# A change to a kernel

A Trainium2 kernel in raw Bass. Each change is traced through the code before it is run; then its result is given, and at the end why.

## The inputs

The reference program's inputs, by name, type and shape:

~~~text
dense_ctx: float32 [512, 16]
ids: int32 [512, 39]
tbl_0: float32 [1000, 16]
tbl_1: float32 [1000, 16]
tbl_2: float32 [1250, 16]
tbl_3: float32 [1000, 16]
tbl_4: float32 [1000, 16]
tbl_5: float32 [125000, 16]
tbl_6: float32 [125000, 16]
tbl_7: float32 [1000, 16]
tbl_8: float32 [1000, 16]
tbl_9: float32 [125000, 16]
tbl_10: float32 [12500, 16]
tbl_11: float32 [125000, 16]
tbl_12: float32 [1250, 16]
tbl_13: float32 [1000, 16]
tbl_14: float32 [12500, 16]
tbl_15: float32 [1000, 16]
tbl_16: float32 [1250, 16]
tbl_17: float32 [125000, 16]
tbl_18: float32 [12500, 16]
tbl_19: float32 [125000, 16]
tbl_20: float32 [1000, 16]
tbl_21: float32 [1000, 16]
tbl_22: float32 [1000, 16]
tbl_23: float32 [1000, 16]
tbl_24: float32 [1000, 16]
tbl_25: float32 [1000, 16]
tbl_26: float32 [1000, 16]
tbl_27: float32 [125000, 16]
tbl_28: float32 [1000, 16]
tbl_29: float32 [12500, 16]
tbl_30: float32 [1250, 16]
tbl_31: float32 [1000, 16]
tbl_32: float32 [125000, 16]
tbl_33: float32 [1000, 16]
tbl_34: float32 [1250, 16]
tbl_35: float32 [125000, 16]
tbl_36: float32 [12500, 16]
tbl_37: float32 [1250, 16]
tbl_38: float32 [1250, 16]
W_top1: float32 [208, 512]
b_top1: float32 [512]
W_top2: float32 [512, 256]
b_top2: float32 [256]
W_top3: float32 [256, 1]
L0_rec_W0: float32 [1521, 128]
L0_rec_W1: float32 [2496, 128]
~~~

## The kernel

This version passes the check below.

~~~python
from contextlib import ExitStack
import numpy as np
import concourse.bass as bass
from concourse import mybir
ALU = mybir.AluOpType
ACT = mybir.ActivationFunctionType
F32 = mybir.dt.float32
I32 = mybir.dt.int32
AX_X = mybir.AxisListType.X
P = 128
F = 39
D = 16
B = 512
NF1 = 64
L = 128
NC = 512
SIZES = [18] + [32] * 15 + [14]
CH = len(SIZES)
FIRST = [sum(SIZES[:c]) for c in range(CH)]
WIDTHS = [D * size for size in SIZES]
PARTS = 3
PICKED = 4
GATHERS = [6, 11, 11, 11] + [10] * 12 + [5]
IDS = sum(GATHERS)
IDS_AT = [sum(GATHERS[:c]) for c in range(CH)]
TAIL_P = PARTS * F
TAIL_F = 4
TAIL_ROWS = 10
TAIL_END = TAIL_P + TAIL_ROWS
FR = TAIL_F * TAIL_ROWS
DIGITS = "0123456789abcdefghijklmnopqrstuvwxyzABCD"
BLOCKS = (
    "fil1ua259Bh4qznxm6eDs7gv0ko8y3bAtdpwrcjCu0ts1b2768z3xBow4enlq5AgkC9drivjapfcDhmy"
    "6450rzw1Cbl2dhkoq3sBxu7iv8njAaD9epmycftgy0Azs1djg2nu3p45wmf6eq7Ccvit9DrlxakbBho8"
    "3021hlu4D5n6fvtBre8wm9Akiasdy7bqjxpocgCzc9613Cx2yeBsj4f5ziptA7lorvuh8makwq0bngDd"
    "0qprjc284d3yDwxe5vostl6Bg7kzn9fuAa1ibmCh9807qhjf3Agp4yx5slC2d6ow1tzaeuvrkbDBcinm"
    "0mondDv2zb3eglAhr5y76juCtws8i4f9Bqaxpkc10hige147aqAw2Bx3tmrosk6Dj8Cfpbn9ylvzduc5"
    "0ljkB1qntAc537p4vdmfgrz629xhs8iaDoCbueywyB1v52mquo3idkz7rDf6txg89Cahn0pblwjcsAe4"
    "df0exb851wsrn27ktC4uA6ph39ozjyBmagilqcvDvx0who1ruagkf2n34b9A5tjDeqiy6sB7pdCm8zlc"
    "0abclsp1mgej2iyAvC3n4oxf9u5kB6wht7zqdD8rh1ekq2topB836a04iArCn5dxDy7mjvgu9wlfszbc"
)
POS = 5
REST = POS - 1
HALF = P // 2
V = 8
HB = NF1 // (P // V)
PAIRS0 = [[(0, 1), (0, 2)], [(1, 2), (1, 3)], [(3, 0), (3, 2)]]
U0 = len(PAIRS0) + 1
U1 = POS * HB // 2
TILES0 = 2 * U0 - 1
TILES1 = POS * HB
L0_AT = [5, 0] + [3] * (CH - 3)
AHEAD = 4
ES = 3
WARM_UP = 11
RING = 4
XS = 2
H1, H2 = 512, 256
M1, M2 = H1 // P, H2 // P
DENSE = 16
LATE = FIRST[CH - 1]
COLS = [(0, LATE), (LATE, B)]
H1_AT, H2_AT, Y_AT, H1_DIRECT_AT = 4, 6, 8, 9
def tower(nc, ids, table_starts, x_index, x_row, h_row, row_key, dense_t, table, w0a, w0b, w1, wt1, b1, wt2, b2, wt3, out):
    with ExitStack() as ctx:
        def sb(name, shape, dt=F32):
            return ctx.enter_context(nc.sbuf_tensor(name, shape, dt))
        def bank(name):
            return ctx.enter_context(nc.psum_tensor(name, [P, NC], F32))
        def sem(name):
            return ctx.enter_context(nc.semaphore(name))
        ids_sb = sb("ids_sb", [P, IDS], I32)
        starts_sb = sb("starts_sb", [P, IDS], I32)
        rows_sb = sb("rows_sb", [P, IDS], I32)
        index_sb = sb("index_sb", [P, POS], I32)
        x_row_sb = sb("x_row_sb", [P, POS, P])
        h_row_sb = sb("h_row_sb", [P, HB, P])
        key_sb = sb("key_sb", [P, PARTS + 1])
        pick_x = sb("pick_x", [P, PARTS, POS, P])
        pick_h = sb("pick_h", [P, HB, P])
        zeros = sb("zeros", [P, NC])
        w0_ij = sb("w0_ij", [P, TILES0, L])
        w0_ji = sb("w0_ji", [P, TILES0, L])
        w0_sum = sb("w0_sum", [P, TILES0, L])
        w1_sb = sb("w1_sb", [P, TILES1, L])
        wt1_a = sb("wt1_a", [P, H1])
        wt1_b = sb("wt1_b", [P, H1])
        wt2_sb = sb("wt2_sb", [P, M1, H2])
        wt3_sb = sb("wt3_sb", [P, M2])
        b1_sb = sb("b1_sb", [P, M1])
        b2_sb = sb("b2_sb", [P, M2])
        e = sb("e", [P, ES, max(GATHERS) * D])
        x_pair = [nc.dram_tensor(f"x_pair{m}", [FR, sum(WIDTHS[2 * m:2 * m + 2])], F32, kind="Internal").ap()
                  if 2 * m >= PICKED else None for m in range((CH + 1) // 2)]
        x = sb("x", [P, XS, POS, 2 * NC])
        h_direct = sb("h_direct", [P, 2, NC])
        h = sb("h", [P, 2, HB, NC])
        prod = sb("prod", [P, RING, 2, NC])
        cur1 = sb("cur1", [P, 2, NC])
        zin_a = sb("zin_a", [P, B])
        zin_b = sb("zin_b", [P, B])
        h1_sb = sb("h1_sb", [P, M1, B])
        h2_sb = sb("h2_sb", [P, M2, B])
        y_sb = sb("y_sb", [1, B])
        acc0 = [bank(f"acc0_{n}") for n in range(2)]
        acc1 = [bank(f"acc1_{n}") for n in range(2)]
        h1_ps = [bank(f"h1_ps{n}") for n in range(M1)]
        h2_ps = acc0
        y_ps = acc1[CH % 2]
        warm_ps = acc1[0]
        h0_ps = h1_ps
        x_ps = [h1_ps + [acc1[1]], [acc1[1], acc0[1]] + h1_ps[:3], h1_ps[3:] + h1_ps[:3] + h1_ps[3:]]
        x_ps.append(x_ps[2])
        ids_in = sem("ids_in")
        index_in = sem("index_in")
        w0_in = sem("w0_in")
        w1_in = sem("w1_in")
        mlp_in = sem("mlp_in")
        rows_ready = sem("rows_ready")
        picks_in = sem("picks_in")
        picks_ready = sem("picks_ready")
        x_mm = [sem(f"x_mm{c}") for c in range(PICKED)]
        x_ready = [sem(f"x_ready{c}") for c in range(PICKED)]
        h0_mm = sem("h0_mm")
        h0_ready = sem("h0_ready")
        zeroed = sem("zeroed")
        gathered = [sem(f"gathered{s}") for s in range(ES)]
        x_stored = [sem(f"x_stored{s}") for s in range(ES)]
        x_in = [[sem(f"x_in{s}_{a}") for a in range(POS)] for s in range(XS)]
        h_in = [[sem(f"h_in{s}_{q}") for q in range(HB // 2)] for s in range(2)]
        w0_ready = sem("w0_ready")
        prod_ready = sem("prod_ready")
        contracted = sem("contracted")
        h_ready = sem("h_ready")
        cur1_ready = sem("cur1_ready")
        direct_summed = sem("direct_summed")
        cur1_summed = sem("cur1_summed")
        h1_mm = sem("h1_mm")
        h1_ready = sem("h1_ready")
        h2_mm = sem("h2_mm")
        h2_ready = sem("h2_ready")
        y_mm = sem("y_mm")
        y_ready = sem("y_ready")
        stored = sem("stored")
        block = ctx.enter_context(nc.Block())
        def unit0(c, k):
            return k if c == 0 else U0 + (c - 1) * (U0 + U1) + L0_AT[c - 1] + k
        def unit1(c, k):
            return U0 + c * (U0 + U1) + k + (U0 if c + 1 < CH and k >= L0_AT[c] else 0)
        def pair_at(c):
            return WIDTHS[c - 1] if c % 2 else 0
        def x_at(c):
            return x[:, c // 2 % XS, :, pair_at(c):pair_at(c) + WIDTHS[c]]
        def has_tail(c):
            return PARTS * GATHERS[c] < SIZES[c]
        def gathered_of(c):
            return 16 * sum(GATHERS[c % ES:c + 1:ES])
        def stored_of(c):
            return 16 * sum(PARTS + (2 if has_tail(n) else 0) for n in range(c % ES, c + 1, ES) if n >= PICKED)
        def loaded_of(m):
            return 16 * (m // XS)
        def spread_of(c):
            return H_IN * (c // 2 + c % 2)
        H_IN = 16 * 2
        MLP_IN = 8 * 16
        @block.sync
        def _(sp):
            sp.dma_start(ids_sb[:, :], ids).then_inc(ids_in, 16)
            sp.dma_start(index_sb[:, :], x_index).then_inc(index_in, 16)
            sp.dma_start(x_row_sb[:, :, :], x_row.broadcast_to([P, POS, P])).then_inc(picks_in, 16)
            sp.dma_start(key_sb[:, :], row_key).then_inc(picks_in, 16)
            sp.dma_start(h_row_sb[:, :, :], h_row.broadcast_to([P, HB, P])).then_inc(picks_in, 16)
            sp.dma_start(w1_sb[:, :, :], w1).then_inc(w1_in, 16)
            for c in range(PICKED, CH):
                sp.wait_ge(gathered[c % ES], gathered_of(c))
                rows = x_pair[c // 2][:, pair_at(c):pair_at(c) + WIDTHS[c]]
                for r in range(PARTS):
                    first = r * GATHERS[c] * D
                    width = min(GATHERS[c] * D, WIDTHS[c] - first)
                    sp.dma_start(rows[0:F, first:first + width],
                                 e[r * F:(r + 1) * F, c % ES, 0:width]).then_inc(x_stored[c % ES], 16)
                for n in range(2 if has_tail(c) else 0):
                    first = (PARTS * GATHERS[c] + n) * D
                    at = n * TAIL_F * D
                    sp.dma_start(
                        rows[:, first:first + D].rearrange("(j k) d -> j k d", k=TAIL_F),
                        e[TAIL_P:TAIL_END, c % ES, at:at + TAIL_F * D].rearrange("j (k d) -> j k d", d=D),
                    ).then_inc(x_stored[c % ES], 16)
            sp.wait_ge(y_ready, len(COLS))
            sp.dma_start(out, y_sb[:, :]).then_inc(stored, 16)
            sp.wait_ge(stored, 16)
        @block.gpsimd
        def _(pool):
            def gather(c, first, end):
                if c >= ES and first == 0:
                    if c - ES < PICKED:
                        pool.wait_ge(x_mm[c - ES], POS)
                    else:
                        pool.wait_ge(x_stored[c % ES], stored_of(c - ES))
                for k in range(first, end):
                    at_k = IDS_AT[c] + k
                    pool.indirect_dma_start(
                        out=e[:, c % ES, k * D:(k + 1) * D], out_offset=None, in_=table,
                        in_offset=bass.IndirectOffsetOnAxis(ap=rows_sb[:, at_k:at_k + 1], axis=0),
                    ).then_inc(gathered[c % ES], 16)
            def load_pair(m):
                chunks = range(2 * m, min(2 * m + 2, CH))
                for c in chunks:
                    pool.wait_ge(x_stored[c % ES], stored_of(c))
                pool.wait_ge(prod_ready, unit1(2 * (m - XS) + 1, U1 - 1) + 1)
                for a in range(POS):
                    pool.indirect_dma_start(
                        out=x[:, m % XS, a, 0:sum(WIDTHS[c] for c in chunks)], out_offset=None,
                        in_=x_pair[m][0:F, :],
                        in_offset=bass.IndirectOffsetOnAxis(ap=index_sb[:, a:a + 1], axis=0),
                    ).then_inc(x_in[m % XS][a], 16)
            pool.wait_ge(ids_in, 32)
            for n, cols in enumerate((slice(0, GATHERS[0]), slice(GATHERS[0], IDS))):
                nc.gpsimd.tensor_tensor(rows_sb[:, cols], ids_sb[:, cols], starts_sb[:, cols],
                                        ALU.add).then_inc(rows_ready, 1)
                pool.wait_ge(rows_ready, n + 1)
                if n == 0:
                    gather(0, 0, GATHERS[0])
            for c in range(1, PICKED + 2):
                gather(c, 0, GATHERS[c])
            gather(PICKED + 2, 0, AHEAD)
            pool.wait_ge(index_in, 16)
            for m in range(PICKED // 2, (CH + 1) // 2):
                load_pair(m)
                for c in (2 * m + 2, 2 * m + 3):
                    if c < CH:
                        gather(c, AHEAD if c % 2 == 0 else 0, GATHERS[c])
                if 2 * m + 4 < CH:
                    gather(2 * m + 4, 0, AHEAD)
        @block.tensor
        def _(pe):
            def contract0(c, k):
                if k == 0 and c >= 2:
                    pe.wait_ge(h_ready, c - 1)
                u = unit0(c, k)
                pe.wait_ge(prod_ready, u + 1)
                for n in range(2 if k < U0 - 1 else 1):
                    t = 2 * k + n
                    ins = nc.tensor.matmul(acc0[c % 2][:, 0:WIDTHS[c]], w0_sum[:, t, :],
                                           prod[:, u % RING, n, 0:WIDTHS[c]],
                                           start=(t == 0), stop=(t == TILES0 - 1))
                ins.then_inc(contracted, 1)
            def contract1(c, k):
                if k == 0 and c >= 2:
                    pe.wait_ge(cur1_ready, c - 1)
                u = unit1(c, k)
                pe.wait_ge(prod_ready, u + 1)
                for n in range(2):
                    t = 2 * k + n
                    ins = nc.tensor.matmul(acc1[c % 2][:, 0:WIDTHS[c]], w1_sb[:, t, :],
                                           prod[:, u % RING, n, 0:WIDTHS[c]],
                                           start=(t == 0), stop=(t == TILES1 - 1))
                ins.then_inc(contracted, 1)
            def mlp_h1(part, half):
                lo, hi = COLS[part]
                last = CH if part else CH - 1
                pe.wait_ge(cur1_summed if half else direct_summed, last)
                for m in range(M1):
                    cols = slice(m * P, (m + 1) * P)
                    w, z = ((wt1_a, zin_a), (wt1_b, zin_b))[half]
                    ins = nc.tensor.matmul(h1_ps[m][:, lo:hi], w[:, cols], z[:, lo:hi],
                                           start=(half == 0), stop=(half == 1))
                    if half:
                        ins.then_inc(h1_mm, 1)
            def mlp_h2(part):
                lo, hi = COLS[part]
                for k in range(M1):
                    pe.wait_ge(h1_ready, part * M1 + k + 1)
                    for m in range(M2):
                        ins = nc.tensor.matmul(h2_ps[m][:, lo:hi], wt2_sb[:, k, m * P:(m + 1) * P],
                                               h1_sb[:, k, lo:hi], start=(k == 0), stop=(k == M1 - 1))
                        if k == M1 - 1:
                            ins.then_inc(h2_mm, 1)
            def mlp_y(part):
                lo, hi = COLS[part]
                for m in range(M2):
                    pe.wait_ge(h2_ready, part * M2 + m + 1)
                    ins = nc.tensor.matmul(y_ps[0:1, lo:hi], wt3_sb[:, m:m + 1], h2_sb[:, m, lo:hi],
                                           start=(m == 0), stop=(m == M2 - 1))
                ins.then_inc(y_mm, 1)
            def pick(c):
                pe.wait_ge(gathered[c % ES], gathered_of(c))
                for a in range(POS):
                    if c == 1 and a >= 2:
                        pe.wait_ge(h0_ready, a - 1)
                    if c >= 2 and a == 0:
                        pe.wait_ge(x_ready[c - 1], POS)
                    if c >= 2 and a == POS - 1:
                        pe.wait_ge(x_ready[c], 1)
                    for r in range(PARTS):
                        first = r * GATHERS[c] * D
                        width = min(GATHERS[c] * D, WIDTHS[c] - first)
                        ins = nc.tensor.matmul(x_ps[c][a][:, first:first + width], pick_x[:, r, a, :],
                                               e[:, c % ES, 0:width], start=True, stop=True)
                    ins.then_inc(x_mm[c], 1)
            pe.wait_ge(zeroed, 1)
            for n in range(WARM_UP):
                nc.tensor.matmul(warm_ps[:, :], zeros[:, 0:P], zeros[:, :], start=True, stop=True)
            pe.wait_ge(picks_ready, PARTS + 1)
            pick(0)
            pe.wait_ge(w0_ready, 1)
            for k in range(U0):
                contract0(0, k)
            pe.wait_ge(x_ready[0], POS)
            pe.wait_ge(h_ready, 1)
            for b in range(HB):
                nc.tensor.matmul(h0_ps[b][:, 0:WIDTHS[0]], pick_h[:, b, :], h_direct[:, 0, 0:WIDTHS[0]],
                                 start=True, stop=True).then_inc(h0_mm, 1)
            pe.wait_ge(w1_in, 16)
            for c in range(CH):
                if c == 2:
                    pick(3)
                for k in range(U1):
                    if c + 1 < CH and k == L0_AT[c]:
                        if c < 2:
                            pick(c + 1)
                            pe.wait_ge(x_ready[c + 1], POS)
                        for k0 in range(U0):
                            contract0(c + 1, k0)
                    contract1(c, k)
                    if c == CH - 1:
                        if k == H1_AT:
                            pe.wait_ge(mlp_in, MLP_IN)
                            mlp_h1(0, 0)
                            mlp_h1(0, 1)
                        if k == H2_AT:
                            pe.wait_ge(h_ready, CH)
                            mlp_h2(0)
                        if k == Y_AT:
                            pe.wait_ge(cur1_ready, CH - 1)
                            mlp_y(0)
                        if k == H1_DIRECT_AT:
                            pe.wait_ge(h1_ready, M1)
                            mlp_h1(1, 0)
            mlp_h1(1, 1)
            pe.wait_ge(h2_ready, M2)
            mlp_h2(1)
            pe.wait_ge(y_ready, 1)
            mlp_y(1)
        @block.scalar
        def _(act):
            act.dma_start(starts_sb[:, :], table_starts).then_inc(ids_in, 16)
            act.dma_start(w0_ij[:, :, :], w0a).then_inc(w0_in, 16)
            act.dma_start(w0_ji[:, :, :], w0b).then_inc(w0_in, 16)
            act.wait_ge(zeroed, 3)
            act.dma_start(wt1_a[0:DENSE, :], wt1[NF1 + L:, :]).then_inc(mlp_in, 16)
            act.dma_start(wt1_a[NF1:P, :], wt1[0:NF1, :]).then_inc(mlp_in, 16)
            act.dma_start(wt1_b[:, :], wt1[NF1:NF1 + L, :]).then_inc(mlp_in, 16)
            act.dma_start(zin_a[0:DENSE, :], dense_t).then_inc(mlp_in, 16)
            act.dma_start(wt2_sb[:, :, :], wt2.rearrange("(m p) n -> p m n", p=P)).then_inc(mlp_in, 16)
            act.dma_start(wt3_sb[:, :], wt3).then_inc(mlp_in, 16)
            act.dma_start(b1_sb[:, :], b1).then_inc(mlp_in, 16)
            act.dma_start(b2_sb[:, :], b2).then_inc(mlp_in, 16)
            def take_h(c):
                act.wait_ge(contracted, unit0(c, U0 - 1) + 1)
                if c >= 2:
                    act.wait_ge(direct_summed, c - 1)
                    if c == 2:
                        act.wait_ge(h0_mm, HB)
                    else:
                        for q in range(HB // 2):
                            act.wait_ge(h_in[c % 2][q], spread_of(c - 2))
                nc.scalar.activation(h_direct[:, c % 2, 0:WIDTHS[c]], acc0[c % 2][:, 0:WIDTHS[c]], ACT.Relu
                                     ).then_inc(h_ready, 1)
                act.wait_ge(h_ready, c + 1)
                if c == 0:
                    for b in range(HB):
                        act.wait_ge(h0_mm, b + 1)
                        nc.scalar.activation(h[:, 0, b, 0:WIDTHS[0]], h0_ps[b][:, 0:WIDTHS[0]], ACT.Copy
                                             ).then_inc(h0_ready, 1)
                    return
                if c >= 2:
                    act.wait_ge(prod_ready, unit1(c - 2, U1 - 1) + 1)
                for b in range(HB):
                    rows = h_direct[b * P // V:(b + 1) * P // V, c % 2, 0:WIDTHS[c]]
                    act.dma_start(h[:, c % 2, b, 0:WIDTHS[c]],
                                  rows.unsqueeze(1).broadcast_to([P // V, V, WIDTHS[c]])
                                  ).then_inc(h_in[c % 2][b // 2], 16)
            def take_cur1(c):
                act.wait_ge(contracted, unit1(c, U1 - 1) + 1)
                if c >= 2:
                    act.wait_ge(cur1_summed, c - 1)
                nc.scalar.activation(cur1[:, c % 2, 0:WIDTHS[c]], acc1[c % 2][:, 0:WIDTHS[c]], ACT.Relu
                                     ).then_inc(cur1_ready, 1)
            def mlp(part):
                lo, hi = COLS[part]
                for m in range(M1):
                    act.wait_ge(h1_mm, part * M1 + m + 1)
                    nc.scalar.activation(h1_sb[:, m, lo:hi], h1_ps[m][:, lo:hi], ACT.Relu,
                                         bias=b1_sb[:, m:m + 1]).then_inc(h1_ready, 1)
                for m in range(M2):
                    act.wait_ge(h2_mm, part * M2 + m + 1)
                    nc.scalar.activation(h2_sb[:, m, lo:hi], h2_ps[m][:, lo:hi], ACT.Relu,
                                         bias=b2_sb[:, m:m + 1]).then_inc(h2_ready, 1)
                act.wait_ge(y_mm, part + 1)
                nc.scalar.activation(y_sb[:, lo:hi], y_ps[0:1, lo:hi], ACT.Copy).then_inc(y_ready, 1)
            def take_x(c):
                for a in range(POS):
                    act.wait_ge(x_mm[c], a + 1)
                    nc.scalar.activation(x_at(c)[:, a, :], x_ps[c][a][:, 0:WIDTHS[c]], ACT.Copy
                                         ).then_inc(x_ready[c], 1)
            take_x(0)
            take_h(0)
            for c in range(CH):
                if c + 1 < CH:
                    if c + 1 < PICKED:
                        take_x(c + 1)
                    take_h(c + 1)
                else:
                    act.wait_ge(mlp_in, MLP_IN)
                    mlp(0)
                take_cur1(c)
            mlp(1)
        @block.vector
        def _(dve):
            def room(u):
                if u >= RING:
                    dve.wait_ge(contracted, u - RING + 1)
            def product0(c, k):
                for a in ((0, 1, 2), (3,), (), (REST,))[k]:
                    if c < PICKED:
                        dve.wait_ge(x_ready[c], a + 1)
                    elif c % 2 == 0:
                        dve.wait_ge(x_in[c // 2 % XS][a], loaded_of(c // 2))
                u = unit0(c, k)
                room(u)
                if k < U0 - 1:
                    (own, first), (_, second) = PAIRS0[k]
                    others = x_at(c)[:, first:second + 1:second - first, :]
                    nc.vector.tensor_tensor(
                        prod[:, u % RING, :, 0:WIDTHS[c]],
                        x_at(c)[:, own, :].unsqueeze(1).broadcast_to([P, 2, WIDTHS[c]]), others,
                        ALU.mult).then_inc(prod_ready, 1)
                else:
                    rest = x_at(c)[:, REST, :]
                    nc.vector.tensor_tensor(prod[0:HALF, u % RING, 0, 0:WIDTHS[c]], rest[0:HALF, :],
                                            rest[0:HALF, :], ALU.mult)
                    nc.vector.tensor_tensor(prod[HALF:P, u % RING, 0, 0:WIDTHS[c]], x_at(c)[HALF:P, 0, :],
                                            rest[HALF:P, :], ALU.mult).then_inc(prod_ready, 1)
            def product1(c, k):
                q, a = divmod(k, POS)
                if a == 0 and c == 0:
                    dve.wait_ge(h0_ready, 2 * q + 2)
                elif a == 0:
                    dve.wait_ge(h_in[c % 2][q], spread_of(c))
                u = unit1(c, k)
                room(u)
                nc.vector.tensor_tensor(
                    prod[:, u % RING, :, 0:WIDTHS[c]],
                    x_at(c)[:, a, :].unsqueeze(1).broadcast_to([P, 2, WIDTHS[c]]),
                    h[:, c % 2, 2 * q:2 * q + 2, 0:WIDTHS[c]], ALU.mult).then_inc(prod_ready, 1)
            def sum_direct(c):
                dve.wait_ge(h_ready, c + 1)
                nc.vector.tensor_reduce(zin_a[NF1:P, FIRST[c]:FIRST[c] + SIZES[c]],
                                        h_direct[NF1:P, c % 2, 0:WIDTHS[c]].rearrange("p (b d) -> p b d", d=D),
                                        AX_X, ALU.add).then_inc(direct_summed, 1)
            def sum_cur1(c):
                dve.wait_ge(cur1_ready, c + 1)
                nc.vector.tensor_reduce(zin_b[:, FIRST[c]:FIRST[c] + SIZES[c]],
                                        cur1[:, c % 2, 0:WIDTHS[c]].rearrange("p (b d) -> p b d", d=D),
                                        AX_X, ALU.add).then_inc(cur1_summed, 1)
            nc.vector.memset(zeros[:, :], 0.0).then_inc(zeroed, 1)
            nc.vector.memset(wt1_a[:, :], 0.0).then_inc(zeroed, 1)
            nc.vector.memset(zin_a[:, :], 0.0).then_inc(zeroed, 1)
            dve.wait_ge(picks_in, 48)
            for n in range(PARTS):
                nc.vector.tensor_scalar(pick_x[:, n, :, :], x_row_sb[:, :, :], key_sb[:, n:n + 1], None,
                                        ALU.is_equal).then_inc(picks_ready, 1)
            nc.vector.tensor_scalar(pick_h[:, :, :], h_row_sb[:, :, :], key_sb[:, PARTS:], None,
                                    ALU.is_equal).then_inc(picks_ready, 1)
            dve.wait_ge(w0_in, 32)
            nc.vector.tensor_tensor(w0_sum[:, :, :], w0_ij[:, :, :], w0_ji[:, :, :],
                                    ALU.add).then_inc(w0_ready, 1)
            for k in range(U0):
                product0(0, k)
            for c in range(CH):
                for k in range(U1):
                    if c + 1 < CH and k == L0_AT[c]:
                        for k0 in range(U0):
                            product0(c + 1, k0)
                    product1(c, k)
                    if k == 1:
                        if c == 0:
                            dve.wait_ge(mlp_in, MLP_IN)
                        sum_direct(c)
                    if k == 3 and c > 0:
                        sum_cur1(c - 1)
            sum_cur1(CH - 1)
def blocks():
    return np.array([DIGITS.index(s) for s in BLOCKS]).reshape(P, POS)
def layer0_rows(rows):
    ij = np.full((P, TILES0), F * F)
    ji = np.full((P, TILES0), F * F)
    pairs = [[pair] * P for pair in sum(PAIRS0, [])] + [[(REST, REST)] * HALF + [(0, REST)] * HALF]
    taken = set()
    for t in range(TILES0):
        for p in range(P):
            a, b = pairs[t][p]
            i, j = rows[p, a], rows[p, b]
            if max(i, j) < F and frozenset((i, j)) not in taken:
                taken.add(frozenset((i, j)))
                ij[p, t] = i * F + j
                ji[p, t] = j * F + i if i != j else F * F
    assert len(taken) == F * (F + 1) // 2
    return ij, ji
def layer1_rows(rows):
    p = np.arange(P)
    at = np.full((P, TILES1), F * NF1)
    for t in range(TILES1):
        q, a, n = t // (2 * POS), t % (2 * POS) // 2, t % 2
        i, j = rows[:, a], (2 * q + n) * (P // V) + p // V
        at[:, t] = np.where(i < F, i * NF1 + j, F * NF1)
    assert len(set(at[at < F * NF1])) == F * NF1 == (at < F * NF1).sum()
    return at
def by_gather(a):
    columns = []
    for c in range(CH):
        size, gathers = SIZES[c], GATHERS[c]
        of_chunk = a[FIRST[c]:FIRST[c] + size]
        out = np.zeros((P, gathers), a.dtype)
        for r in range(PARTS):
            samples = of_chunk[r * gathers:(r + 1) * gathers]
            out[r * F:(r + 1) * F, :len(samples)] = samples.T
        for n, sample in enumerate(of_chunk[PARTS * gathers:]):
            last = np.zeros(FR, a.dtype)
            last[:F] = sample
            out[TAIL_P:TAIL_END, n * TAIL_F:(n + 1) * TAIL_F] = last.reshape(TAIL_ROWS, TAIL_F)
        columns.append(out)
    return np.concatenate(columns, 1)
def row_keys():
    key = np.full((P, PARTS + 1), -1)
    for r in range(PARTS):
        key[r * F:(r + 1) * F, r] = np.arange(F)
    key[:, PARTS] = np.arange(P)
    return key.astype(np.float32)
def with_zero_row(w):
    return np.concatenate([w, np.zeros((1, w.shape[1]), w.dtype)])
def kernel(**inputs):
    import concourse.bacc as bacc
    from concourse.bass_utils import run_bass_kernel_spmd
    a = {k: np.ascontiguousarray(v) for k, v in inputs.items()}
    rows = blocks()
    w0 = with_zero_row(a["L0_rec_W0"])
    ij, ji = layer0_rows(rows)
    tables = [a[f"tbl_{f}"] for f in range(F)]
    starts = np.cumsum([0] + [len(t) for t in tables[:-1]]).astype(np.int32)
    arrays = {
        "ids": by_gather(a["ids"]),
        "table_starts": by_gather(np.broadcast_to(starts, (B, F))),
        "x_index": np.where(rows < F, rows, 0).astype(np.int32),
        "x_row": np.where(rows < F, rows, 0).T.astype(np.float32)[None],
        "h_row": (np.arange(HB)[:, None] * (P // V) + np.arange(P) // V).astype(np.float32)[None],
        "row_key": row_keys(),
        "dense_t": np.ascontiguousarray(a["dense_ctx"].T),
        "table": np.concatenate(tables),
        "w0a": w0[ij],
        "w0b": w0[ji],
        "w1": with_zero_row(a["L0_rec_W1"])[layer1_rows(rows)],
        "wt1": a["W_top1"],
        "b1": np.ascontiguousarray(a["b_top1"].reshape(M1, P).T),
        "wt2": a["W_top2"],
        "b2": np.ascontiguousarray(a["b_top2"].reshape(M2, P).T),
        "wt3": np.ascontiguousarray(a["W_top3"].reshape(M2, P).T),
    }
    nc = bacc.Bacc("TRN2", target_bir_lowering=False, num_devices=1)
    t = {k: nc.dram_tensor(k, v.shape, mybir.dt.from_np(v.dtype), kind="ExternalInput").ap()
         for k, v in arrays.items()}
    out = nc.dram_tensor("y", (1, B), F32, kind="ExternalOutput").ap()
    tower(nc, t["ids"], t["table_starts"], t["x_index"], t["x_row"], t["h_row"],
          t["row_key"], t["dense_t"], t["table"],
          t["w0a"], t["w0b"], t["w1"], t["wt1"], t["b1"], t["wt2"], t["b2"], t["wt3"], out)
    r = run_bass_kernel_spmd(nc, [arrays], core_ids=[0])
    return r.results[0]["y"].reshape(B, 1)
~~~

## The check

Each version is built for the chip and then run in the instruction-level simulator with its race detector on. The run must end, and the outputs must be finite and agree with the reference within bounds. A version can fail by a data race, a semaphore race, a deadlock, NaN or inf, wrong values, a read of memory that it has not written, or a refusal by the build. The simulator fills memory that was never written with NaN and refuses most reads of bytes that still belong to an earlier tile.

## Change 1, to the kernel above

~~~diff
--- before.py
+++ after.py
@@ -49,7 +49,8 @@
 U1 = POS * HB // 2
 TILES0 = 2 * U0 - 1
 TILES1 = POS * HB
-L0_AT = [5, 0] + [3] * (CH - 3)
+L0_AT = [5, 0] + [1] * (CH - 3)
+HALVES = [(0, P // 2), (P // 2, P)]
 AHEAD = 4
 ES = 3
 WARM_UP = 11
@@ -102,15 +103,16 @@
         h1_sb = sb("h1_sb", [P, M1, B])
         h2_sb = sb("h2_sb", [P, M2, B])
         y_sb = sb("y_sb", [1, B])
-        acc0 = [bank(f"acc0_{n}") for n in range(2)]
-        acc1 = [bank(f"acc1_{n}") for n in range(2)]
-        h1_ps = [bank(f"h1_ps{n}") for n in range(M1)]
+        acc0 = [bank(f"acc0_{half}") for half in range(2)]
+        acc1 = [[bank(f"acc1_{n}_{half}") for half in range(2)] for n in range(2)]
+        spare = [bank(f"spare{n}") for n in range(2)]
+        h1_ps = spare + acc1[CH % 2]
         h2_ps = acc0
-        y_ps = acc1[CH % 2]
-        warm_ps = acc1[0]
-        h0_ps = h1_ps
-        x_ps = [h1_ps + [acc1[1]], [acc1[1], acc0[1]] + h1_ps[:3], h1_ps[3:] + h1_ps[:3] + h1_ps[3:]]
-        x_ps.append(x_ps[2])
+        y_ps = acc0[0]
+        warm_ps = acc1[0][1]
+        h0_ps = acc1[1] + spare
+        x_ps = [acc1[1] + spare + acc1[0][:1], acc0 + acc1[1] + spare[:1], spare[::-1] + acc1[1] + spare[1:],
+                spare + acc1[0] + spare[:1]]
         ids_in = sem("ids_in")
         index_in = sem("index_in")
         w0_in = sem("w0_in")
@@ -131,6 +133,10 @@
         w0_ready = sem("w0_ready")
         prod_ready = sem("prod_ready")
         contracted = sem("contracted")
+        h_copied = sem("h_copied")
+        cur1_copied = sem("cur1_copied")
+        h_added = sem("h_added")
+        cur1_added = sem("cur1_added")
         h_ready = sem("h_ready")
         cur1_ready = sem("cur1_ready")
         direct_summed = sem("direct_summed")
@@ -235,26 +241,28 @@
         @block.tensor
         def _(pe):
             def contract0(c, k):
-                if k == 0 and c >= 2:
-                    pe.wait_ge(h_ready, c - 1)
+                if k == 0 and c >= 1:
+                    pe.wait_ge(h_added, c)
                 u = unit0(c, k)
                 pe.wait_ge(prod_ready, u + 1)
                 for n in range(2 if k < U0 - 1 else 1):
                     t = 2 * k + n
-                    ins = nc.tensor.matmul(acc0[c % 2][:, 0:WIDTHS[c]], w0_sum[:, t, :],
-                                           prod[:, u % RING, n, 0:WIDTHS[c]],
-                                           start=(t == 0), stop=(t == TILES0 - 1))
+                    for half, (lo, hi) in enumerate(HALVES):
+                        ins = nc.tensor.matmul(acc0[half][:, 0:WIDTHS[c]], w0_sum[lo:hi, t, :],
+                                               prod[lo:hi, u % RING, n, 0:WIDTHS[c]],
+                                               start=(t == 0), stop=(t == TILES0 - 1))
                 ins.then_inc(contracted, 1)
             def contract1(c, k):
                 if k == 0 and c >= 2:
-                    pe.wait_ge(cur1_ready, c - 1)
+                    pe.wait_ge(cur1_added, c - 1)
                 u = unit1(c, k)
                 pe.wait_ge(prod_ready, u + 1)
                 for n in range(2):
                     t = 2 * k + n
-                    ins = nc.tensor.matmul(acc1[c % 2][:, 0:WIDTHS[c]], w1_sb[:, t, :],
-                                           prod[:, u % RING, n, 0:WIDTHS[c]],
-                                           start=(t == 0), stop=(t == TILES1 - 1))
+                    for half, (lo, hi) in enumerate(HALVES):
+                        ins = nc.tensor.matmul(acc1[c % 2][half][:, 0:WIDTHS[c]], w1_sb[lo:hi, t, :],
+                                               prod[lo:hi, u % RING, n, 0:WIDTHS[c]],
+                                               start=(t == 0), stop=(t == TILES1 - 1))
                 ins.then_inc(contracted, 1)
             def mlp_h1(part, half):
                 lo, hi = COLS[part]
@@ -314,7 +322,9 @@
             pe.wait_ge(w1_in, 16)
             for c in range(CH):
                 if c == 2:
+                    pe.wait_ge(cur1_added, 1)
                     pick(3)
+                    pe.wait_ge(x_ready[3], 4)
                 for k in range(U1):
                     if c + 1 < CH and k == L0_AT[c]:
                         if c < 2:
@@ -326,21 +336,21 @@
                     if c == CH - 1:
                         if k == H1_AT:
                             pe.wait_ge(mlp_in, MLP_IN)
+                            pe.wait_ge(cur1_added, CH - 1)
                             mlp_h1(0, 0)
                             mlp_h1(0, 1)
                         if k == H2_AT:
-                            pe.wait_ge(h_ready, CH)
+                            pe.wait_ge(h_added, CH)
                             mlp_h2(0)
                         if k == Y_AT:
-                            pe.wait_ge(cur1_ready, CH - 1)
                             mlp_y(0)
                         if k == H1_DIRECT_AT:
                             pe.wait_ge(h1_ready, M1)
                             mlp_h1(1, 0)
             mlp_h1(1, 1)
             pe.wait_ge(h2_ready, M2)
+            pe.wait_ge(y_ready, 1)
             mlp_h2(1)
-            pe.wait_ge(y_ready, 1)
             mlp_y(1)
         @block.scalar
         def _(act):
@@ -360,12 +370,15 @@
                 act.wait_ge(contracted, unit0(c, U0 - 1) + 1)
                 if c >= 2:
                     act.wait_ge(direct_summed, c - 1)
-                    if c == 2:
-                        act.wait_ge(h0_mm, HB)
-                    else:
-                        for q in range(HB // 2):
-                            act.wait_ge(h_in[c % 2][q], spread_of(c - 2))
-                nc.scalar.activation(h_direct[:, c % 2, 0:WIDTHS[c]], acc0[c % 2][:, 0:WIDTHS[c]], ACT.Relu
+                if c == 2:
+                    act.wait_ge(h0_mm, HB)
+                elif c > 2:
+                    for q in range(HB // 2):
+                        act.wait_ge(h_in[c % 2][q], spread_of(c - 2))
+                nc.scalar.activation(h_direct[:, c % 2, 0:WIDTHS[c]], acc0[1][:, 0:WIDTHS[c]], ACT.Copy
+                                     ).then_inc(h_copied, 1)
+                act.wait_ge(h_added, c + 1)
+                nc.scalar.activation(h_direct[:, c % 2, 0:WIDTHS[c]], h_direct[:, c % 2, 0:WIDTHS[c]], ACT.Relu
                                      ).then_inc(h_ready, 1)
                 act.wait_ge(h_ready, c + 1)
                 if c == 0:
@@ -385,7 +398,10 @@
                 act.wait_ge(contracted, unit1(c, U1 - 1) + 1)
                 if c >= 2:
                     act.wait_ge(cur1_summed, c - 1)
-                nc.scalar.activation(cur1[:, c % 2, 0:WIDTHS[c]], acc1[c % 2][:, 0:WIDTHS[c]], ACT.Relu
+                nc.scalar.activation(cur1[:, c % 2, 0:WIDTHS[c]], acc1[c % 2][1][:, 0:WIDTHS[c]], ACT.Copy
+                                     ).then_inc(cur1_copied, 1)
+                act.wait_ge(cur1_added, c + 1)
+                nc.scalar.activation(cur1[:, c % 2, 0:WIDTHS[c]], cur1[:, c % 2, 0:WIDTHS[c]], ACT.Relu
                                      ).then_inc(cur1_ready, 1)
             def mlp(part):
                 lo, hi = COLS[part]
@@ -454,6 +470,21 @@
                     prod[:, u % RING, :, 0:WIDTHS[c]],
                     x_at(c)[:, a, :].unsqueeze(1).broadcast_to([P, 2, WIDTHS[c]]),
                     h[:, c % 2, 2 * q:2 * q + 2, 0:WIDTHS[c]], ALU.mult).then_inc(prod_ready, 1)
+            def add_h(c):
+                dve.wait_ge(h_copied, c + 1)
+                nc.vector.tensor_tensor(h_direct[:, c % 2, 0:WIDTHS[c]], acc0[0][:, 0:WIDTHS[c]],
+                                        h_direct[:, c % 2, 0:WIDTHS[c]], ALU.add).then_inc(h_added, 1)
+            def add_cur1(c):
+                dve.wait_ge(cur1_copied, c + 1)
+                nc.vector.tensor_tensor(cur1[:, c % 2, 0:WIDTHS[c]], acc1[c % 2][0][:, 0:WIDTHS[c]],
+                                        cur1[:, c % 2, 0:WIDTHS[c]], ALU.add).then_inc(cur1_added, 1)
+            def add_behind(u):
+                for n in range(1, CH):
+                    if unit0(n, U0 - 1) + RING == u:
+                        add_h(n)
+                for n in range(CH - 1):
+                    if unit1(n, U1 - 1) + RING == u:
+                        add_cur1(n)
             def sum_direct(c):
                 dve.wait_ge(h_ready, c + 1)
                 nc.vector.tensor_reduce(zin_a[NF1:P, FIRST[c]:FIRST[c] + SIZES[c]],
@@ -478,18 +509,22 @@
                                     ALU.add).then_inc(w0_ready, 1)
             for k in range(U0):
                 product0(0, k)
+            add_h(0)
             for c in range(CH):
                 for k in range(U1):
                     if c + 1 < CH and k == L0_AT[c]:
                         for k0 in range(U0):
                             product0(c + 1, k0)
+                            add_behind(unit0(c + 1, k0))
                     product1(c, k)
+                    add_behind(unit1(c, k))
                     if k == 1:
                         if c == 0:
                             dve.wait_ge(mlp_in, MLP_IN)
                         sum_direct(c)
-                    if k == 3 and c > 0:
+                    if k == (3 if c + 1 < CH else 4) and c > 0:
                         sum_cur1(c - 1)
+            add_cur1(CH - 1)
             sum_cur1(CH - 1)
 def blocks():
     return np.array([DIGITS.index(s) for s in BLOCKS]).reshape(P, POS)
~~~

### Trace

1. Diff in order.
- `L0_AT` becomes `[5, 0] + [1] * 14`; `HALVES` gives partitions 0-63 and 64-127.
- PSUM: `acc0` is two banks, one per half; `acc1` is four (parity by half); `spare` is two. `h1_ps`, `y_ps`, `warm_ps`, `h0_ps` and `x_ps` are remapped.
- New semaphores: `h_copied`, `cur1_copied`, `h_added`, `cur1_added`.
- `contract0`/`contract1`: two K=64 matmuls per tile, with waits on `h_added` and `cur1_added`.
- Main PE loop: extra waits around `pick(3)`; MLP waits move.
- `take_h`/`take_cur1` on ScalarE: copy half 1, wait for the add, then Relu in place.
- VectorE: `add_h`, `add_cur1`, `add_behind`; the last `sum_cur1` inside the loop moves to k=4.

2. Unit numbers. U0=4, HB=4, U1=10, RING=4, CH=17. `unit0(0,k)` = 0..3. `unit1(0,0..4)` = 4..8, `unit0(1,·)` = 9..12, `unit1(0,5..9)` = 13..17. `unit0(2,·)` = 4+14+0+k = 18..21, `unit1(1,·)` = 22..31. Then `unit1(2,0)` = 32, `unit0(3,·)` = 33..36, `unit1(2,1..9)` = 37..45. The last chunk has `unit1(16,·)` = 228..237. The numbering matches the loop order of PE and VectorE.

3. PSUM space and operand legality. 2+4+2 = 8 banks of 2 KiB, exactly the eight available. Each add has one PSUM input and one SBUF input, so the one-PSUM-input limit for VectorE in the Trainium skill's PSUM page is met. The K=64 matmuls start at partitions 0 and 64 for both operands. The two row halves write different banks (`acc0[0]`/`acc0[1]`, `acc1[c % 2][0]`/`[1]`), which respects that page's warning about different row tiles in one bank. Each half's own first matmul has start at t=0 in its own bank, so neither clears the other's bits. Closed.

4. Are the first bank reuses ordered? `pick(0)` writes `acc1[1][0]`, `acc1[1][1]`, `spare0`, `spare1`, `acc1[0][0]`. The h0 matmuls reuse the first four after `pe.wait_ge(x_ready[0], POS)`. That same wait covers `contract1(0,0)` in `acc1[0][0]`. `pick(1)` writes `acc0[0]`, `acc0[1]`, `acc1[1][0]`, `acc1[1][1]`, `spare0`. PE has already waited `h_ready` 1, behind `h_added` 1, so both readers of `acc0` are finished. Positions 2, 3, 4 wait `h0_ready` 1, 2, 3, and those are h0 banks 0, 1, 2. Closed by `pe.wait_ge(h0_ready, a - 1)`.

5. Does chunk 0's new handshake end? VectorE issues the four units of `product0(0, k)`, which fit the ring, then `add_h(0)` waits `h_copied` 1. ScalarE runs `take_x(0)`, then in `take_h(0)` waits `contracted` 4, copies `acc0[1]`, and waits `h_added` 1. VectorE adds, then Relu gives `h_ready` 1. PE goes on to the h0 matmuls. ScalarE's copies bring `h0_ready` to 4. No cycle here.

6. Where does `add_behind` put the adds?
- `add_h(1)`: 12+4 = 16, after `product1(0,8)`.
- `add_cur1(0)`: 17+4 = 21, after `product0(2,3)`.
- `add_h(2)`: 21+4 = 25, after `product1(1,3)`.
- `add_cur1(1)`: 31+4 = 35, after `product0(3,2)`.
- `add_h(3)`: 40, after `product1(2,4)`.
- Last: `unit1(15,9)` = 227, so `add_cur1(15)` comes at 231, after `product1(16,3)`, before `sum_cur1(15)` at k=4. `add_cur1(16)` follows the loop.
Every add is reached once in numbering. The open question is whether the products in front of an add need something ScalarE releases only after that add.

7. Test this for `add_h(1)`. ScalarE's order is `take_x(1)`, `take_h(1)`, `take_cur1(0)`. VectorE reaches unit 16 with products of x chunk 0 and `h0_ready` at 4, plus chunk 1's x from `take_x(1)`, which precedes `take_h(1)`. `room(16)` needs `contracted` 13, which PE gives after `pick(1)` and `contract0(1,3)`. The copy and the add then complete. `h_added` reaches 2, and the Relu and the h DMAs of chunk 1 follow. This one closes.

8. Test it for `add_cur1(0)`. After units 16 and 17, VectorE enters c=1. There `L0_AT[1]` is 0, so at k=0 it runs `product0(2, k0)` for k0=0..3 first, and only after k0=3 does `add_behind(21)` call `add_cur1(0)`. Chunk 2 is below PICKED=4, so `product0(2,0)` begins with `dve.wait_ge(x_ready[c], a + 1)`, that is `x_ready[2]` at least 1.

`x_ready[2]` is incremented only in `take_x(2)`. The ScalarE loop is `if c + 1 < PICKED: take_x(c + 1)`, `take_h(c + 1)`, then `take_cur1(c)`. Hence `take_x(2)` belongs to trip c=1 and lies behind `take_cur1(0)` of trip c=0.

`take_cur1(0)` waits `contracted` 18, copies `acc1[0][1]` (raising `cur1_copied` to 1), then executes the new `act.wait_ge(cur1_added, c + 1)`, needing 1.

The only increment of `cur1_added` is in `add_cur1`, and for chunk 0 its only call is the one after unit 21.

9. Can anything break that ring? VectorE is stopped before unit 18 on `x_ready[2]`. ScalarE is stopped on `cur1_added` 1. `contracted` 18 is obtainable, since units 0..17 are all produced, so ScalarE really reaches the wait. PE meanwhile enters `pick(2)`: `x_ready[1]` is 5, it writes `spare1`, `spare0`, `acc1[1][0]`, `acc1[1][1]`, then stops at `pe.wait_ge(x_ready[c], 1)` for a=4. It could not help anyway, because `x_mm[2]` is consumed only by `take_x(2)`. GpSimd and SP increment neither semaphore. The hold is a cycle of two engines: VectorE needs `take_x(2)`, which follows `take_cur1(0)`, which needs VectorE's `add_cur1(0)`, which follows `product0(2,0)`.

The former code had no such edge: `take_cur1(0)` went straight to Relu without a VectorE answer.

10. Remaining places. `pick(3)` at c=2 uses `spare0`, `spare1`, `acc1[0][0]`, `acc1[0][1]`, `spare0`. It is preceded by `cur1_added` 1 and followed by `x_ready[3]` 4, which covers both `acc1[0]` readers before `contract1(2,0)`. Similarly, `add_cur1(1)` sits after `product0(3,2)`, needing `x_ready[3]` 4, while `take_x(3)` is behind `take_cur1(1)`. That is a second cycle of the same shape, never reached. From chunk 4 on, x comes from DMA through `x_in`, so this shape ends.

11. Does another fault come sooner? Before unit 18, the new accesses are the half banks, `h_direct` in place, and `cur1` half 1. The `h_direct` copy, add and Relu are chained by `h_copied`, `h_added` and `h_ready`. `sum_direct(0)` waits `h_ready` 1. `contract0(1,0)` waits `h_added` 1 and follows `x_ready[1]` 5. The banks of `pick(2)` were released by `x_ready[1]` 5, with `spare1` read earlier on ScalarE, whose queue the Trainium skill calls strict FIFO. No race or unwritten read is found ahead of the stall.

12. Weighing. The cycle of steps 8 and 9 depends on no timing and is met in the first trips: `cur1_added` stays 0 and `x_ready[2]` stays 0. The second cycle at chunk 3 would follow it. The forecast is a deadlock, with VectorE before unit 18 and ScalarE inside `take_cur1(0)`.

Verdict before the run: it deadlocks (chance of passing: 3 in 100).

### Result

The version deadlocked.

~~~text
DeadlockException: Deadlock detected!
simulate(): machine quiescent with 23 timeline(s) still parked — deadlock:
  Core 0: ACT waits for DVE, DVE waits for ACT.
  Core 0: ACT is stuck at I-2178 (Activation, kernel.py:404): cur1_added (Sem145) is 0 and must be >= 1. DVE I-2581 (TensorTensor, kernel.py:479) would add 1, but comes 9 instructions after I-2568, where DVE is stuck; 16 more instructi
~~~

## Trying a fix

Steps 8 and 9 found this fault: ACT waits for `cur1_added` 1, which only DVE's `add_cur1(0)` gives, parked behind `product0(2, 0)`. Step 10's chunk 3 cycle has the same slip. Adding directly after `product1(n, U1 - 1)` for both chunks cures it and keeps the split banks.

~~~diff
--- before.py
+++ after.py
@@ -484,5 +484,5 @@
                         add_h(n)
                 for n in range(CH - 1):
-                    if unit1(n, U1 - 1) + RING == u:
+                    if unit1(n, U1 - 1) + (RING if n + 2 >= PICKED else 0) == u:
                         add_cur1(n)
             def sum_direct(c):
~~~

`add_cur1(0)` now follows unit 17 and `add_cur1(1)` unit 31. They need `contracted` 18 and 32, reachable from products already issued, so `take_x(2)` and `take_x(3)` follow. `add_cur1(2)` stays at unit 49, where chunk 4 comes through `x_in`. Adds still alternate in ScalarE's order: 16, 17, 25, 31, 40, 49. The remaining risk is a fault in the bank reuse of `pick(3)` or the MLP tail, which the stall hid; a recount finds their readers ordered. Chance of passing: 87 in 100.

The patched version passed the check.

The run confirms that both early adds, placed after units 17 and 31, end the deadlock, and that the bank reuse and the MLP tail behind it pass; the patched version was not run on a chip. The patch cures the fault and keeps the split banks. It gives up the four-unit delay for chunks 0 and 1, where VectorE waits for the last contraction before issuing more products. No run tested the chunk 1 part alone.

## Why change 1 failed

The rule is from the code: each engine meets its waits in program order, so an answer must not stand behind a wait that the asking engine satisfies only after receiving it. Formerly `take_cur1` needed no VectorE answer for its own chunk, so DVE's wait on `x_ready[2]` closed no cycle.

A chip would hang too (not run): the debugging page of the Trainium skill lists unsatisfiable semaphore waits as a hang cause.

The trace in hindsight. The forecast of a deadlock was right, with the right cause; steps 8 and 9 decided it.

Step 9 has one false statement: "`x_mm[2]` is consumed only by `take_x(2)`". `gather(5, ...)` also runs `pool.wait_ge(x_mm[c - ES], POS)` with c - ES = 2. GpSimd is a further waiter and supplies neither semaphore, so the cycle stands.

The second cycle in step 10 was never reached. Its shape follows from the code, and the patched version moves that add as well.

To carry over. When a change makes one engine wait for an answer from another engine, walk the answering engine's program up to that answer and check each wait on the way against what the asking engine does only afterwards, itself or through a third engine, especially in early chunks fed by a different path.
